# Gather ring widened from 16 to 32 slots, with the raw edge arrays moved into the ring's memory

A Trainium2 kernel in raw Bass, reviewed for correctness before it was run.

## The reference

~~~python
import numpy as np
import jax
import jax.numpy as jnp
def _softmax(x, axis=-1):
    return jax.nn.softmax(x, axis=axis)
def _gelu(x):
    return jax.nn.gelu(x, approximate=True)
def _silu(x):
    return jax.nn.silu(x)
def _sigmoid(x):
    return jax.nn.sigmoid(x)
def _layernorm(x, axis=-1, eps=1e-05):
    m = jnp.mean(x, axis=axis, keepdims=True)
    v = jnp.var(x, axis=axis, keepdims=True)
    return (x - m) / jnp.sqrt(v + eps)
def _scatter_add(tgt, idx, src, axis=0):
    return tgt.at[idx].add(src)
def _segment_sum(src, seg, n):
    return jax.ops.segment_sum(src, seg, n)
kernel_name = 'mk_gnn_resnorm_d1_gnn_r8_704003'
def setup_inputs(seed: int=0):
    np.random.seed(seed)
    _w = jnp.asarray
    def _rec_inputs():
        import jax
        import jax.numpy as jnp
        _gk = jax.random.key(seed)
        x = -0.0003713 + 1 * jax.random.normal(jax.random.fold_in(_gk, 1), (6250, 256), jnp.float32)
        src = jax.random.randint(jax.random.fold_in(_gk, 2), (200000,), 0, 6250, jnp.int32)
        dst = jnp.minimum((6250 * jax.random.uniform(jax.random.fold_in(_gk, 3), (200000,)) ** 2.0).astype(jnp.int32), 49999)
        _o = jnp.argsort(dst, stable=True)
        src = src[_o]
        dst = dst[_o]
        edge_type_8 = jax.random.randint(jax.random.fold_in(_gk, 12), (200000,), 0, 8, jnp.int32)
        return (x, src, dst, edge_type_8)
    x, src, dst, edge_type_8 = _rec_inputs()
    def _L0_gnn_setup():
        import jax, jax.numpy as jnp
        import numpy as np
        N_NODES = 6250
        N_EDGES = 37500
        N_REL = 8
        D = 256
        N_LAYERS = 3
        def _rgcn_layer(x, W, root, bias, src, dst, seg):
            agg = jax.ops.segment_sum(x[src], seg, num_segments=N_REL * N_NODES)
            agg = agg.reshape(N_REL, N_NODES, -1)
            return jnp.einsum('rnd,rde->ne', agg, W) + x @ root + bias
        key = jax.random.key(seed)
        k1, k2, k3, k4, k5 = jax.random.split(key, 5)
        x = jax.random.normal(k1, (N_NODES, D), dtype=jnp.float32)
        scale = 1.0 / np.sqrt(D)
        weights = jax.random.normal(k2, (N_LAYERS, N_REL, D, D), dtype=jnp.float32) * scale
        roots = jax.random.normal(k3, (N_LAYERS, D, D), dtype=jnp.float32) * scale
        biases = jnp.zeros((N_LAYERS, D), dtype=jnp.float32)
        edge_index = jax.random.randint(k4, (2, N_EDGES), 0, N_NODES, dtype=jnp.int64)
        edge_type = jax.random.randint(k5, (N_EDGES,), 0, N_REL, dtype=jnp.int64)
        return {'x': x, 'weights': weights, 'roots': roots, 'biases': biases, 'edge_index': edge_index, 'edge_type': edge_type}
    _L0_gnn_all = _L0_gnn_setup()
    _L0_gnn_in = {k: v for k, v in _L0_gnn_all.items() if k in ('weights', 'roots', 'biases')}
    del _L0_gnn_all
    return {'x': x, 'src': src, 'dst': dst, 'edge_type_8': edge_type_8, 'L0_gnn_weights': _L0_gnn_in['weights'], 'L0_gnn_roots': _L0_gnn_in['roots'], 'L0_gnn_biases': _L0_gnn_in['biases']}
def reference(x, src, dst, edge_type_8, L0_gnn_weights, L0_gnn_roots, L0_gnn_biases):
    import jax
    import jax.numpy as jnp
    def _L0_gnn_ref(x, weights, roots, biases, edge_index, edge_type):
        import jax, jax.numpy as jnp
        import numpy as np
        N_NODES = 6250
        N_EDGES = 37500
        N_REL = 8
        D = 256
        N_LAYERS = 3
        def _rgcn_layer(x, W, root, bias, src, dst, seg):
            agg = jax.ops.segment_sum(x[src], seg, num_segments=N_REL * N_NODES)
            agg = agg.reshape(N_REL, N_NODES, -1)
            return jnp.einsum('rnd,rde->ne', agg, W) + x @ root + bias
        src, dst = (edge_index[0], edge_index[1])
        seg = edge_type * N_NODES + dst
        h = x
        for l in range(N_LAYERS - 1):
            h = jax.nn.relu(_rgcn_layer(h, weights[l], roots[l], biases[l], src, dst, seg))
        h = jax.nn.sigmoid(_rgcn_layer(h, weights[-1], roots[-1], biases[-1], src, dst, seg))
        return h
    edge_index = jnp.stack([src, dst])
    x = _layernorm(x + _L0_gnn_ref(x, L0_gnn_weights, L0_gnn_roots, L0_gnn_biases, edge_index, edge_type_8), axis=-1)
    return x
_drawn_inputs = setup_inputs
def setup_inputs(seed=0):
    import zlib
    import numpy as np
    out = dict(_drawn_inputs(seed))
    spreads = {'L0_gnn_biases': (0.0, 0.1)}
    factors = {}
    for name, (base, spread) in spreads.items():
        noise = np.random.default_rng([zlib.crc32(name.encode()), seed]).standard_normal(out[name].shape)
        drawn = base * np.exp(spread * noise) if base else spread * noise
        out[name] = jnp.asarray(drawn.astype(out[name].dtype))
    for name, factor in factors.items():
        out[name] = (out[name] * factor).astype(out[name].dtype)
    return out
~~~

## The kernel before

This version passed the check below.

~~~python
import concourse.bass as bass
from concourse import mybir
from contextlib import ExitStack
F32 = mybir.dt.float32
I32 = mybir.dt.int32
ALU = mybir.AluOpType
ACT = mybir.ActivationFunctionType
AXX = mybir.AxisListType.X
ds = bass.ds
P = 128
SLOTS = 16
PAIRS = SLOTS // 2
LOG_PAIRS = PAIRS.bit_length() - 1
PLAN = 8
COLS = 512
NO_NODE = float(1 << 20)
FAR = 2048.0
def relational_graph_layers(nc, x, src, dst, edge_type, weights, roots, biases, out):
    N, D = x.shape
    E = src.shape[0]
    L, R = weights.shape[0], weights.shape[1]
    T = -(-N // P)
    LAST = N - (T - 1) * P
    C = -(-E // P)
    CB = -(-(C + SLOTS + 3) // P)
    CP = CB * P
    FULL = E // P
    FB = FULL // P
    KD = D // P
    RD = R * D
    YG = RD // COLS
    HG = YG // 2
    EPS = 1e-5
    ctx = ExitStack()
    with ctx:
        def sb(name, shape, dt=F32):
            return ctx.enter_context(nc.sbuf_tensor(name, shape, dt))
        def sem(name):
            return ctx.enter_context(nc.semaphore(name))
        ytab = [nc.dram_tensor(f"ytab{i}", (T * P, RD), F32).ap() for i in range(2)]
        yrow = [y.rearrange("n (r e) -> (n r) e", e=D) for y in ytab]
        w_sb = sb("w_sb", [P, L, KD, RD])
        root_sb = sb("root_sb", [P, L, KD, D])
        bias_sb = sb("bias_sb", [1, L * D])
        hroot = sb("hroot", [P, T, D])
        rows_t = sb("rows_t", [P, CP], I32)
        dst_t = sb("dst_t", [P, CP])
        node_no = sb("node_no", [P, T * P])
        ident = sb("ident", [P, P])
        ones = sb("ones", [P, P])
        nought = sb("nought", [1, D], mybir.dt.bfloat16)
        bias_all = sb("bias_all", [P, L, D])
        eps = sb("eps", [P, 1])
        plan = sb("plan", [1, (T + 1) * PLAN], I32)
        gath = sb("gath", [P, SLOTS, D])
        gath_flat = gath[:, :, :].rearrange("p s d -> p (s d)")
        rowslot = sb("rowslot", [P, SLOTS], I32)
        hot = sb("hot", [P, 4, P])
        xin = sb("xin", [P, 2, D])
        h_sb = sb("h_sb", [P, D])
        s_sb = sb("s_sb", [P, D])
        h_t = sb("h_t", [P, 2, KD, P])
        ystage = sb("ystage", [P, RD])
        stats = sb("stats", [P, 6])
        mv = sb("mv", [P, 2])
        std = sb("std", [P, 1])
        rstd = sb("rstd", [P, 1])
        z_sb = sb("z_sb", [P, D])
        o_sb = sb("o_sb", [P, D])
        src_r = sb("src_r", [P, CP], I32)
        typ_r = sb("typ_r", [P, CP], I32)
        dst_r = sb("dst_r", [P, CP], I32)
        late = w_sb[:, 1:3, :, :].rearrange("p l k n -> p (l k n)")
        rows_f = late[:, 0:CP]
        dst_f = late[:, CP:2 * CP]
        dst_v = late[:, 2 * CP:3 * CP]
        spread_hi = dst_v
        reach_lo = rows_f
        reach = dst_f
        spread = late[:, 3 * CP:4 * CP]
        chunk_no = gath_flat[:, 0:CP]
        part_no = sb("part_no", [P, 1])
        lo = sb("lo", [P, 1])
        hi = sb("hi", [P, 1])
        dlow = sb("dlow", [P, CB])
        dhigh = sb("dhigh", [P, CB])
        tri = sb("tri", [P, P])
        shift = sb("shift", [P, P])
        v = {name: sb(name, [P, 1]) for name in (
            "last_1", "from_end", "first_far", "first", "last", "is_window", "is_last", "first_quad",
            "last_quad", "quads", "same", "many", "share", "end", "end_up", "start", "twice")}
        vi = {name: sb(name, [P, 1], I32) for name in ("i0", "i1", "i2", "i3", "i4", "i5")}
        part_1 = sb("part_1", [P, 1])
        next_quad = sb("next_quad", [P, 1])
        counts = sb("counts", [P, 2])
        plan_c = sb("plan_c", [P, PLAN], I32)
        bank = [ctx.enter_context(nc.psum_tensor(f"bank{i}", [P, COLS], F32)) for i in range(8)]
        acc = bank[0]
        ps_t = [bank[1], bank[7]]
        ps_r = bank[2]
        ps_y = bank[3:3 + YG]
        consts_pool = sem("consts_pool")
        pads = sem("pads")
        edges_in = sem("edges_in")
        w0_in = sem("w0_in")
        late_in = sem("late_in")
        dve_step = sem("dve_step")
        edge_rows = sem("edge_rows")
        tr_ready = sem("tr_ready")
        tr_taken = sem("tr_taken")
        spread_ready = sem("spread_ready")
        span_ready = sem("span_ready")
        span_taken = sem("span_taken")
        steps_ready = sem("steps_ready")
        sum_ready = sem("sum_ready")
        plan_ready = sem("plan_ready")
        plan_in = sem("plan_in")
        x_in = [sem(f"x_in{i}") for i in range(2)]
        xt_done = sem("xt_done")
        ht_copied = sem("ht_copied")
        r_ready = sem("r_ready")
        r_taken = sem("r_taken")
        y_ready = sem("y_ready")
        y_taken = sem("y_taken")
        y_stored = [sem(f"y_stored{i}") for i in range(2)]
        slots_free = sem("slots_free")
        rows_ready = sem("rows_ready")
        gathered = [sem(f"gathered{i}") for i in range(SLOTS)]
        arrived = sem("arrived")
        hot_ready = sem("hot_ready")
        acc_ready = sem("acc_ready")
        acc_taken = sem("acc_taken")
        sig_done = sem("sig_done")
        res_in = sem("res_in")
        stats_done = sem("stats_done")
        std_done = sem("std_done")
        o_ready = sem("o_ready")
        norm_step = sem("norm_step")
        z_ready = sem("z_ready")
        h_ready = sem("h_ready")
        sum_done = sem("sum_done")
        bias_ready = sem("bias_ready")
        bias_taken = sem("bias_taken")
        res_done = sem("res_done")
        bn_done = sem("bn_done")
        o_stored = sem("o_stored")
        block = ctx.enter_context(nc.Block())
        def edge_view(a):
            return a[0:FB * P * P].rearrange("(b p e) -> p b e", p=P, e=P)
        MOST = T * CP // 2
        def planned(eng, t, k, least=0, most=MOST):
            return eng.value_load(plan[0:1, ds(t * PLAN + k, 1)], min_val=least, max_val=most)
        def window(eng, t):
            return planned(eng, t, 0), planned(eng, t, 1, 2), planned(eng, t, 2, 0, C // 2), planned(eng, t, 3)
        def totals(eng):
            end = planned(eng, T, 1, PAIRS)
            return end, end + planned(eng, T, 3)
        def column(c, n=1):
            return ds(nc.s_assert_within(c, 0, CP - n, skip_runtime_bounds_check_because=(
                "a window's steps end at most SLOTS + 1 chunks past its last chunk")), n)
        @block.sync
        def _(sp):
            sp.wait_ge(pads, 1)
            for raw, given in ((src_r, src), (typ_r, edge_type), (dst_r, dst)):
                sp.dma_start(raw[:, 0:FB * P].rearrange("p (b e) -> p b e", e=P),
                             edge_view(given)).then_inc(edges_in, 16)
                sp.dma_start(raw[0:FULL - FB * P, FB * P:(FB + 1) * P],
                             given[FB * P * P:FULL * P].rearrange("(p e) -> p e", e=P)).then_inc(edges_in, 16)
                sp.dma_start(raw[FULL - FB * P:FULL - FB * P + 1, FB * P:FB * P + E - FULL * P],
                             given[FULL * P:E].rearrange("(p e) -> p e", p=1)).then_inc(edges_in, 16)
            sp.dma_start(xin[:, 0, :], x[0:P, :]).then_inc(x_in[0], 16)
            sp.dma_start(w_sb[:, 0, :, :].rearrange("p k (r e) -> p k r e", e=D)[:, 0],
                         weights[0, :, 0:P, :].rearrange("r k e -> k r e")).then_inc(w0_in, 16)
            sp.dma_start(w_sb[:, 0, :, :].rearrange("p k (r e) -> p k r e", e=D)[:, 1],
                         weights[0, :, P:D, :].rearrange("r k e -> k r e")).then_inc(w0_in, 16)
            for l in range(L):
                sp.dma_start(root_sb[:, l, :, :], roots[l].rearrange("(k p) e -> p k e", p=P)).then_inc(w0_in, 16)
            sp.dma_start(bias_sb[:, :], biases.rearrange("(a l) e -> a (l e)", a=1)).then_inc(w0_in, 16)
            sp.dma_start(xin[:, 1, :], x[P:2 * P, :]).then_inc(x_in[1], 16)
            with sp.Fori(2, T - 2, 2) as t:
                for i in range(2):
                    sp.wait_ge(xt_done, t + i - 1)
                    sp.dma_start(xin[:, i, :], x[ds((t + i) * P, P), :]).then_inc(x_in[i], 16)
            sp.wait_ge(xt_done, T - 2)
            sp.dma_start(xin[0:LAST, 0, :], x[(T - 1) * P:N, :]).then_inc(x_in[0], 16)
            sp.wait_ge(plan_ready, 1)
            sp.dma_start(plan[0:1, :].rearrange("a (t k) -> a t k", k=PLAN), plan_c[0:T + 1, :]).then_inc(plan_in, 16)
            for l in range(1, L):
                for k in range(KD):
                    sp.dma_start(w_sb[:, l, k, :].rearrange("p (r e) -> p r e", e=D),
                                 weights[l, :, k * P:(k + 1) * P, :].rearrange("r k e -> k r e")).then_inc(late_in, 16)
            sp.wait_ge(plan_in, 16)
            total, _ = totals(sp)
            for l in range(L):
                with sp.Fori(0, total, PAIRS) as s:
                    landed = sp.snap((total * l + s) * 2 + 16)
                    for i in range(SLOTS):
                        sp.wait_ge(gathered[i], landed)
                        if i % 2:
                            sp.sem_inc(arrived, 1)
        @block.gpsimd
        def _(pool):
            pool.iota(part_no[:, :], [[0, 1]], base=0, channel_multiplier=1,
                      allow_small_or_imprecise_dtypes=True).then_inc(consts_pool, 1)
            pool.iota(node_no[:, :], [[1, T * P]], base=0, channel_multiplier=0,
                      allow_small_or_imprecise_dtypes=True).then_inc(consts_pool, 1)
            pool.iota(chunk_no, [[1, CP]], base=1, channel_multiplier=0,
                      allow_small_or_imprecise_dtypes=True).then_inc(consts_pool, 1)
            pool.wait_ge(plan_in, 16)
            total, _ = totals(pool)
            for l in range(L):
                pool.wait_ge(y_stored[0], 16 * T * (l + 1))
                pool.wait_ge(y_stored[1], 16 * T * (l + 1))
                with pool.Fori(0, total, PAIRS) as s:
                    quads = pool.snap((total * l + s) >> 1)
                    for i in range(SLOTS):
                        if i % 4 == 0:
                            pool.wait_ge(rows_ready, quads + (i // 4 + 1))
                            pool.nop(nofuse=True)
                        pool.indirect_dma_start(
                            out=gath[:, i, :], out_offset=None, in_=yrow[l % 2],
                            in_offset=bass.IndirectOffsetOnAxis(ap=rowslot[:, i:i + 1], axis=0),
                        ).then_inc(gathered[i], 16)
        @block.scalar
        def _(act):
            def h_t_copy(n, i, again=True):
                act.wait_ge(xt_done, n + 1)
                if again:
                    act.wait_ge(y_ready, (n - 1) * YG)
                nc.scalar.copy(h_t[:, i, :, :].rearrange("p k m -> p (k m)"),
                               ps_t[i][:, 0:D]).then_inc(ht_copied, 1)
            def y_take(n, again=True):
                act.wait_ge(r_ready, n + 1)
                nc.scalar.copy(hroot[:, ds(n, 1), :], ps_r[:, 0:D]).then_inc(r_taken, 1)
                for half in range(2):
                    if again:
                        act.wait_ge(y_stored[half], n * 16)
                    for k in range(half * HG, (half + 1) * HG):
                        act.wait_ge(y_ready, n * YG + (k + 1))
                        nc.scalar.copy(ystage[:, k * COLS:(k + 1) * COLS], ps_y[k][:, :]).then_inc(y_taken, 1)
                    y_store(n, n, half, ytab[0])
            def y_store(n, t, half, table):
                act.wait_ge(y_taken, n * YG + (half + 1) * HG)
                w = HG * COLS
                act.dma_start(table[ds(t * P, P), half * w:(half + 1) * w],
                              ystage[:, half * w:(half + 1) * w]).then_inc(y_stored[half], 16)
            h_t_copy(0, 0, False)
            h_t_copy(1, 1, False)
            y_take(0, False)
            with act.Fori(1, T - 3, 2) as t:
                h_t_copy(t + 1, 0)
                y_take(t)
                h_t_copy(t + 2, 1)
                y_take(t + 1)
            h_t_copy(T - 1, 0)
            for t in (T - 2, T - 1):
                y_take(t)
            act.wait_ge(plan_in, 16)
            _, steps = totals(act)
            def name_rows(l, t):
                first, end, chunk, twice = window(act, t)
                new = planned(act, t, 4)
                used = act.snap(steps * l + twice + 2)
                with act.Fori(new, end, 2) as g:
                    act.wait_ge(slots_free, g + used)
                    nc.scalar.copy(rowslot[:, ds((g & (PAIRS - 2)) * 2, 4)],
                                   rows_t[:, column((chunk + (g - first)) * 2, 4)]).then_inc(rows_ready, 1)
            for l in range(L - 1):
                def store_both(t):
                    for half in range(2):
                        y_store((l + 1) * T + t, t, half, ytab[(l + 1) % 2])
                name_rows(l, 0)
                name_rows(l, 1)
                with act.Fori(2, T) as t:
                    name_rows(l, t)
                    store_both(t - 2)
                store_both(T - 2)
                store_both(T - 1)
            def last_steps(t):
                def at(lag):
                    return not isinstance(t, int) or 0 <= t - lag < T
                if at(1):
                    rows = LAST if isinstance(t, int) and t - 1 == T - 1 else P
                    if not isinstance(t, int) or t >= 2:
                        act.wait_ge(stats_done, t - 1)
                    act.dma_start(xin[0:rows, 0, :], x[ds((t - 1) * P, rows), :]).then_inc(res_in, 16)
                    act.wait_ge(sum_done, t)
                    nc.scalar.activation(hroot[:, ds(t - 1, 1), :], hroot[:, ds(t - 1, 1), :],
                                         ACT.Sigmoid).then_inc(sig_done, 1)
                if at(2):
                    act.wait_ge(stats_done, t - 1)
                    nc.scalar.activation(std[:, :], mv[:, 1:2], ACT.Sqrt, bias=eps[:, 0:1]).then_inc(std_done, 1)
                if at(3):
                    rows = LAST if isinstance(t, int) and t - 3 == T - 1 else P
                    act.wait_ge(o_ready, t - 2)
                    act.dma_start(out[ds((t - 3) * P, rows), :], o_sb[0:rows, :]).then_inc(o_stored, 16)
            for t in range(4):
                name_rows(L - 1, t)
                last_steps(t)
            with act.Fori(4, T) as t:
                name_rows(L - 1, t)
                last_steps(t)
            for t in range(T, T + 3):
                last_steps(t)
            act.wait_ge(o_stored, 16 * T)
        @block.vector
        def _(dve):
            chain = [0]
            def link(made):
                chain[0] += 1
                made.then_inc(dve_step, 1)
                dve.wait_ge(dve_step, chain[0])
            V = nc.vector
            V.memset(src_r[:, FB * P:CP], 0)
            V.memset(typ_r[:, FB * P:CP], 0)
            V.memset(rowslot[:, :], 0)
            V.memset(ones[:, :], 1.0)
            V.memset(nought[:, :], 0.0)
            V.memset(plan_c[:, :], 0)
            V.memset(eps[:, :], EPS)
            link(V.memset(dst_r[:, FB * P:CP], int(NO_NODE)))
            dve.sem_inc(pads, 1)
            dve.wait_ge(consts_pool, 3)
            V.tensor_scalar(ident[:, :], node_no[:, 0:P], part_no[:, 0:1], None, ALU.is_equal)
            V.tensor_scalar(tri[:, :], node_no[:, 0:P], part_no[:, 0:1], None, ALU.is_ge)
            V.tensor_scalar(lo[:, :], part_no[:, :], float(P), None, ALU.mult)
            V.tensor_scalar(hi[:, :], part_no[:, :], float(P), float(P), ALU.mult, ALU.add)
            V.tensor_scalar(v["is_window"][:, :], part_no[:, :], float(T), None, ALU.is_lt)
            V.tensor_scalar(v["is_last"][:, :], part_no[:, :], float(T - 1), None, ALU.is_ge)
            link(V.tensor_scalar(part_1[:, :], part_no[:, :], 1.0, None, ALU.add))
            V.tensor_scalar(shift[:, :], node_no[:, 0:P], part_1[:, 0:1], None, ALU.is_equal)
            dve.wait_ge(edges_in, 9 * 16)
            V.scalar_tensor_tensor(rows_f, src_r[:, :], float(R), typ_r[:, :], ALU.mult, ALU.add)
            link(V.tensor_copy(dst_f, dst_r[:, :]))
            dve.sem_inc(edge_rows, 1)
            link(V.scalar_tensor_tensor(dst_v, dst_f, NO_NODE / 2, dst_f, ALU.is_lt, ALU.mult))
            by_chunk = "p (b e) -> p b e"
            V.tensor_reduce(dlow[:, :], dst_f.rearrange(by_chunk, e=P), AXX, ALU.min)
            link(V.tensor_reduce(dhigh[:, :], dst_v.rearrange(by_chunk, e=P), AXX, ALU.max))
            for end, made in ((dlow, spread), (dhigh, spread_hi)):
                V.tensor_tensor(made.rearrange(by_chunk, e=P), ident[:, :].unsqueeze(1).broadcast_to([P, CB, P]),
                                end[:, :].unsqueeze(2).broadcast_to([P, CB, P]), ALU.mult).then_inc(spread_ready, 1)
            for i, to in enumerate((rows_t, dst_t)):
                for b in range(4):
                    dve.wait_ge(tr_ready, 4 * i + b + 1)
                    w = min(COLS, CP - b * COLS)
                    V.tensor_copy(to[:, b * COLS:b * COLS + w], bank[4 * i + b][:, 0:w]).then_inc(tr_taken, 1)
            for b in range(4):
                dve.wait_ge(span_ready, b + 1)
                w = min(COLS, CP - b * COLS)
                V.tensor_scalar(reach_lo[:, b * COLS:b * COLS + w], bank[b][:, 0:w], hi[:, 0:1], None,
                                ALU.is_lt).then_inc(span_taken, 1)
            dve.wait_ge(span_taken, 4)
            for b in range(4):
                dve.wait_ge(span_ready, b + 5)
                w = min(COLS, CP - b * COLS)
                V.scalar_tensor_tensor(reach[:, b * COLS:b * COLS + w], bank[4 + b][:, 0:w], lo[:, 0:1],
                                       reach_lo[:, b * COLS:b * COLS + w], ALU.is_ge, ALU.mult).then_inc(span_taken, 1)
            dve.wait_ge(span_taken, 8)
            link(V.tensor_tensor(reach_lo, reach, chunk_no, ALU.mult))
            link(V.tensor_reduce(v["last_1"][:, :], reach_lo, AXX, ALU.max))
            link(V.tensor_scalar(spread, chunk_no, -1.0, FAR + 1, ALU.mult, ALU.add))
            link(V.tensor_tensor(reach_lo, reach, spread, ALU.mult))
            link(V.tensor_reduce(v["from_end"][:, :], reach_lo, AXX, ALU.max))
            link(V.tensor_scalar(v["first_far"][:, :], v["from_end"][:, :], -1.0, FAR, ALU.mult, ALU.add))
            link(V.tensor_scalar(v["first"][:, :], v["first_far"][:, :], float(C - 1), None, ALU.min))
            link(V.scalar_tensor_tensor(v["last"][:, :], v["last_1"][:, :], -1.0, v["first"][:, :], ALU.add, ALU.max))
            V.tensor_copy(vi["i0"][:, :], v["first"][:, :])
            link(V.tensor_copy(vi["i1"][:, :], v["last"][:, :]))
            V.tensor_scalar(vi["i2"][:, :], vi["i0"][:, :], 2, None, ALU.arith_shift_right)
            link(V.tensor_scalar(vi["i3"][:, :], vi["i1"][:, :], 2, None, ALU.arith_shift_right))
            V.tensor_copy(v["first_quad"][:, :], vi["i2"][:, :])
            link(V.tensor_copy(v["last_quad"][:, :], vi["i3"][:, :]))
            link(V.tensor_scalar(next_quad[:, :], v["last_quad"][:, :], 1.0, None, ALU.add))
            dve.sem_inc(steps_ready, 1)
            link(V.tensor_tensor(v["many"][:, :], next_quad[:, :], v["first_quad"][:, :], ALU.subtract))
            link(V.tensor_tensor(v["quads"][:, :], v["many"][:, :], v["is_window"][:, :], ALU.mult))
            dve.wait_ge(sum_ready, 1)
            link(V.scalar_tensor_tensor(v["same"][:, :], v["first_quad"][:, :], 1.0, acc[:, 0:1], ALU.add, ALU.is_equal))
            link(V.scalar_tensor_tensor(counts[:, 1:2], v["quads"][:, :], 2.0, v["same"][:, :], ALU.is_ge, ALU.mult))
            link(V.tensor_tensor(counts[:, 0:1], v["quads"][:, :], counts[:, 1:2], ALU.subtract))
            dve.sem_inc(steps_ready, 1)
            dve.wait_ge(sum_ready, 2)
            V.tensor_scalar(v["end"][:, :], acc[:, 2:3], 2.0, None, ALU.mult)
            V.tensor_scalar(plan_c[:, 3:4], acc[:, 3:4], 2.0, None, ALU.mult)
            V.tensor_scalar(v["twice"][:, :], counts[:, 0:1], 2.0, None, ALU.mult)
            link(V.tensor_scalar(v["share"][:, :], counts[:, 1:2], 2.0, None, ALU.mult))
            link(V.tensor_tensor(v["start"][:, :], v["end"][:, :], v["twice"][:, :], ALU.subtract))
            V.tensor_copy(plan_c[:, 4:5], v["start"][:, :])
            V.tensor_tensor(plan_c[:, 0:1], v["start"][:, :], v["share"][:, :], ALU.subtract)
            V.tensor_scalar(plan_c[:, 2:3], v["first_quad"][:, :], 2.0, None, ALU.mult)
            link(V.tensor_scalar(vi["i4"][:, :], v["end"][:, :], float(PAIRS - 1), None, ALU.add))
            link(V.tensor_scalar(vi["i5"][:, :], vi["i4"][:, :], LOG_PAIRS, LOG_PAIRS, ALU.arith_shift_right, ALU.arith_shift_left))
            link(V.tensor_tensor(v["end_up"][:, :], vi["i5"][:, :], v["end"][:, :], ALU.subtract))
            link(V.tensor_tensor(v["many"][:, :], v["end_up"][:, :], v["is_last"][:, :], ALU.mult))
            link(V.tensor_tensor(plan_c[:, 1:2], v["many"][:, :], v["end"][:, :], ALU.add))
            dve.sem_inc(plan_ready, 1)
            dve.wait_ge(plan_in, 16)
            _, steps = totals(dve)
            def one_hots(l, t):
                first, end, chunk, twice = window(dve, t)
                used = dve.snap(steps * l + twice + (PAIRS - 1))
                nodes = dve.snap(t * P)
                with dve.Fori(first, end, 2) as g:
                    c = dve.snap((chunk + (g - first)) * 2)
                    wanted = [dve.snap(g + used + j) for j in range(2)]
                    of = [c, dve.snap(c + 2)]
                    for j in range(2):
                        dve.wait_ge(slots_free, wanted[j])
                        V.tensor_tensor(hot[:, 2 * j:2 * j + 2, :],
                                        node_no[:, ds(nodes, P)].unsqueeze(1).broadcast_to([P, 2, P]),
                                        dst_t[:, column(of[j], 2)].unsqueeze(2).broadcast_to([P, 2, P]),
                                        ALU.is_equal).then_inc(hot_ready, 1)
            def flat(ap):
                return ap.rearrange("p a d -> p (a d)")
            def layer_sum(l, t, to):
                dve.wait_ge(acc_ready, l * T + t + 1)
                V.tensor_tensor(s_sb[:, :], acc[:, 0:D], flat(hroot[:, ds(t, 1), :]), ALU.add).then_inc(acc_taken, 1)
                dve.wait_ge(acc_taken, l * T + t + 1)
                return V.tensor_tensor(to, s_sb[:, :], bias_all[:, l, :], ALU.add)
            def next_h(l, t):
                layer_sum(l, t, z_sb[:, :]).then_inc(z_ready, 1)
                dve.wait_ge(z_ready, l * T + t + 1)
                V.tensor_scalar(h_sb[:, :], z_sb[:, :], 0.0, None, ALU.max).then_inc(h_ready, 1)
            def empty_products(n, t):
                dve.wait_ge(r_ready, n + 1)
                V.tensor_copy(flat(hroot[:, ds(t, 1), :]), ps_r[:, 0:D]).then_inc(r_taken, 1)
                for half in range(2):
                    dve.wait_ge(y_stored[half], n * 16)
                    for k in range(half * HG, (half + 1) * HG):
                        dve.wait_ge(y_ready, n * YG + (k + 1))
                        V.tensor_copy(ystage[:, k * COLS:(k + 1) * COLS], ps_y[k][:, :]).then_inc(y_taken, 1)
            def h_t_copy(n):
                dve.wait_ge(xt_done, n + 1)
                V.tensor_copy(h_t[:, 0, :, :].rearrange("p k m -> p (k m)"), ps_t[0][:, 0:D]).then_inc(ht_copied, 1)
            dve.wait_ge(bias_ready, 1)
            V.tensor_copy(bias_all[:, 0, :], bank[0][:, 0:D])
            V.tensor_copy(bias_all[:, 1, :], bank[0][:, D:2 * D])
            V.tensor_copy(bias_all[:, 2, :], ps_t[1][:, 0:D]).then_inc(bias_taken, 1)
            for l in range(L - 1):
                def n(t):
                    return (l + 1) * T + t
                one_hots(l, 0)
                next_h(l, 0)
                h_t_copy(n(0))
                with dve.Fori(1, T) as t:
                    one_hots(l, t)
                    next_h(l, t)
                    empty_products(n(t) - 1, t - 1)
                    h_t_copy(n(t))
                empty_products(n(T - 1), T - 1)
            def last_steps(t):
                def at(lag):
                    return not isinstance(t, int) or 0 <= t - lag < T
                if at(0):
                    layer_sum(L - 1, t, flat(hroot[:, ds(t, 1), :])).then_inc(sum_done, 1)
                if at(2):
                    dve.wait_ge(std_done, t - 1)
                    if not isinstance(t, int) or t >= 3:
                        dve.wait_ge(o_stored, 16 * (t - 2))
                    V.reciprocal(rstd[:, :], std[:, :]).then_inc(norm_step, 1)
                    dve.wait_ge(norm_step, t - 1)
                    V.tensor_scalar(o_sb[:, :], z_sb[:, :], mv[:, 0:1],
                                    rstd[:, 0:1], ALU.subtract, ALU.mult).then_inc(o_ready, 1)
                if at(1):
                    dve.wait_ge(sig_done, t)
                    dve.wait_ge(res_in, 16 * t)
                    if not isinstance(t, int) or t >= 2:
                        dve.wait_ge(o_ready, t - 1)
                    V.tensor_tensor(z_sb[:, :], hroot[:, ds(t - 1, 1), :].rearrange("p a d -> p (a d)"),
                                    xin[:, 0, :], ALU.add).then_inc(res_done, 1)
                    dve.wait_ge(res_done, t)
                    V.bn_stats(stats[:, :], z_sb[:, :]).then_inc(bn_done, 1)
                    dve.wait_ge(bn_done, t)
                    dve.nop(nofuse=True)
                    V.bn_aggr(mv[:, :], stats[:, :]).then_inc(stats_done, 1)
            for t in range(3):
                one_hots(L - 1, t)
                last_steps(t)
            with dve.Fori(3, T) as t:
                one_hots(L - 1, t)
                last_steps(t)
            for t in range(T, T + 2):
                last_steps(t)
        @block.tensor
        def _(pe):
            mm = nc.tensor.matmul
            pe.sem_inc(slots_free, PAIRS)
            pe.wait_ge(edge_rows, 1)
            for i, given in enumerate((rows_f, dst_f)):
                for b in range(CB):
                    made = nc.tensor.transpose(bank[4 * i + b // 4][:, (b % 4) * P:(b % 4 + 1) * P],
                                               given[:, b * P:(b + 1) * P], ident[:, :])
                    if b % 4 == 3 or b == CB - 1:
                        made.then_inc(tr_ready, 1)
            pe.wait_ge(tr_taken, 8)
            for i, given in enumerate((spread, spread_hi)):
                pe.wait_ge(spread_ready, i + 1)
                for b in range(4):
                    w = min(COLS, CP - b * COLS)
                    mm(bank[4 * i + b][:, 0:w], lhsT=ones[:, :], rhs=given[:, b * COLS:b * COLS + w],
                       start=True, stop=True).then_inc(span_ready, 1)
            pe.wait_ge(span_taken, 8)
            pe.wait_ge(w0_in, 16 * (KD + L + 1))
            def transposed(given, i):
                for k in range(KD):
                    made = nc.tensor.transpose(ps_t[i][:, k * P:(k + 1) * P], given[:, k * P:(k + 1) * P], ident[:, :])
                made.then_inc(xt_done, 1)
            def x_tile(n, i, again=True):
                pe.wait_ge(x_in[i], 8 * (n - i) + 16)
                if again:
                    pe.wait_ge(ht_copied, n - 1)
                transposed(xin[:, i, :], i)
            def products(n, i, l, again=True):
                pe.wait_ge(ht_copied, n + 1)
                if again:
                    pe.wait_ge(r_taken, n)
                for k in range(KD):
                    made = mm(ps_r[:, 0:D], lhsT=h_t[:, i, k, :], rhs=root_sb[:, l, k, :],
                              start=(k == 0), stop=(k == KD - 1))
                made.then_inc(r_ready, 1)
                for g in range(YG):
                    if again:
                        pe.wait_ge(y_taken, n * YG + (g + 1 - YG))
                    for k in range(KD):
                        made = mm(ps_y[g][:, :], lhsT=h_t[:, i, k, :], rhs=w_sb[:, l, k, g * COLS:(g + 1) * COLS],
                                  start=(k == 0), stop=(k == KD - 1))
                    made.then_inc(y_ready, 1)
            x_tile(0, 0, False)
            x_tile(1, 1, False)
            products(0, 0, 0, False)
            pe.wait_ge(steps_ready, 1)
            mm(acc[:, 0:1], lhsT=shift[:, :], rhs=next_quad[:, :], start=True, stop=True).then_inc(sum_ready, 1)
            x_tile(2, 0)
            products(1, 1, 0)
            x_tile(3, 1)
            products(2, 0, 0)
            pe.wait_ge(steps_ready, 2)
            mm(acc[:, 2:4], lhsT=tri[:, :], rhs=counts[:, :], start=True, stop=True).then_inc(sum_ready, 1)
            with pe.Fori(3, T - 3, 2) as t:
                x_tile(t + 1, 0)
                products(t, 1, 0)
                x_tile(t + 2, 1)
                products(t + 1, 0, 0)
            x_tile(T - 1, 0)
            products(T - 2, 1, 0)
            products(T - 1, 0, 0)
            pe.wait_ge(plan_in, 16)
            mm(bank[0][:, 0:2 * D], lhsT=ones[0:1, :], rhs=bias_sb[0:1, 0:2 * D], start=True, stop=True)
            mm(ps_t[1][:, 0:D], lhsT=ones[0:1, :], rhs=bias_sb[0:1, 2 * D:3 * D],
               start=True, stop=True).then_inc(bias_ready, 1)
            pe.wait_ge(bias_taken, 1)
            total, steps = totals(pe)
            def add_steps(l, t):
                first, end, chunk, twice = window(pe, t)
                mm(acc[:, 0:D], lhsT=nought[0:1, 0:P], rhs=nought[0:1, :], start=True, stop=False)
                step = pe.snap(steps * l + twice)
                before = pe.snap(total * l + 2)
                with pe.Fori(first, end, 2) as g:
                    at = pe.snap((g & (PAIRS - 2)) * (2 * D))
                    of = [at] + [pe.snap(at + i * D) for i in range(1, 4)]
                    wanted = [pe.snap(g + step + (j + 1)) for j in range(2)]
                    pe.wait_ge(arrived, g + before)
                    for i in range(4):
                        if i % 2 == 0:
                            pe.wait_ge(hot_ready, wanted[i // 2])
                        made = mm(acc[:, 0:D], lhsT=hot[:, i, :], rhs=gath_flat[:, ds(of[i], D)],
                                  start=False, stop=False)
                        if i % 2:
                            made.then_inc(slots_free, 1)
                mm(acc[:, 0:D], lhsT=nought[0:1, 0:P], rhs=nought[0:1, :], start=False, stop=True).then_inc(acc_ready, 1)
            def transpose_h(l, t):
                pe.wait_ge(h_ready, l * T + t + 1)
                transposed(h_sb, 0)
            for l in range(L - 1):
                def n(t):
                    return (l + 1) * T + t
                add_steps(l, 0)
                transpose_h(l, 0)
                if l == 0:
                    pe.wait_ge(late_in, 16 * (L - 1) * KD)
                with pe.Fori(1, T) as t:
                    add_steps(l, t)
                    products(n(t) - 1, 0, l + 1)
                    transpose_h(l, t)
                products(n(T - 1), 0, l + 1)
            add_steps(L - 1, 0)
            with pe.Fori(1, T) as t:
                pe.wait_ge(acc_taken, (L - 1) * T + t)
                add_steps(L - 1, t)
_INS = ['x', 'src', 'dst', 'edge_type_8', 'L0_gnn_weights', 'L0_gnn_roots', 'L0_gnn_biases']
def kernel(**inputs):
    import numpy as _np
    import concourse.bacc as _bacc
    from concourse import mybir as _mybir
    from concourse.bass_utils import run_bass_kernel_spmd as _run
    nc = _bacc.Bacc("TRN2", target_bir_lowering=False, num_devices=1)
    arrays, args = {}, []
    for name in _INS:
        a = _np.ascontiguousarray(inputs[name])
        arrays[f"in_{name}"] = a
        args.append(nc.dram_tensor(f"in_{name}", a.shape, _mybir.dt.from_np(a.dtype), kind="ExternalInput").ap())
    out = nc.dram_tensor("out_0", inputs['x'].shape, _mybir.dt.float32, kind="ExternalOutput").ap()
    relational_graph_layers(nc, *args, out)
    r = _run(nc, [arrays], core_ids=[0])
    return r.results[0]["out_0"]
~~~

## The change

The version deepens the ring of gathered source rows from 16 to 32 slots, so that more indirect DMAs are in flight ahead of the matmuls that sum them. To pay for the larger `gath`, the raw edge arrays `src_r`, `typ_r` and `dst_r` lose their own SBUF tensors. They become int32 views of `gath_flat` beside `chunk_no`, since all of them are needed only before the first gather. The loops, masks and rounding of the plan follow through `SLOTS`, `PAIRS` and `LOG_PAIRS`.

~~~diff
--- before.py
+++ after.py
@@ -7,9 +7,9 @@
 ACT = mybir.ActivationFunctionType
 AXX = mybir.AxisListType.X
 ds = bass.ds
 P = 128
-SLOTS = 16
+SLOTS = 32
 PAIRS = SLOTS // 2
 LOG_PAIRS = PAIRS.bit_length() - 1
 PLAN = 8
 COLS = 512
@@ -66,11 +66,8 @@
         std = sb("std", [P, 1])
         rstd = sb("rstd", [P, 1])
         z_sb = sb("z_sb", [P, D])
         o_sb = sb("o_sb", [P, D])
-        src_r = sb("src_r", [P, CP], I32)
-        typ_r = sb("typ_r", [P, CP], I32)
-        dst_r = sb("dst_r", [P, CP], I32)
         late = w_sb[:, 1:3, :, :].rearrange("p l k n -> p (l k n)")
         rows_f = late[:, 0:CP]
         dst_f = late[:, CP:2 * CP]
         dst_v = late[:, 2 * CP:3 * CP]
@@ -78,8 +75,9 @@
         reach_lo = rows_f
         reach = dst_f
         spread = late[:, 3 * CP:4 * CP]
         chunk_no = gath_flat[:, 0:CP]
+        src_r, typ_r, dst_r = (gath_flat[:, i * CP:(i + 1) * CP].bitcast(I32) for i in range(1, 4))
         part_no = sb("part_no", [P, 1])
         lo = sb("lo", [P, 1])
         hi = sb("hi", [P, 1])
         dlow = sb("dlow", [P, CB])
~~~

## The check

The check is the build for the chip, then a run in the instruction-level simulator with its race detector on. The run must end, and the outputs must be finite and agree with the reference within bounds. The ways it can end:

A. it passes
B. a data race: two accesses to the same memory (SBUF, PSUM or DRAM) that nothing orders, a PSUM bank conflict among them
C. a semaphore race: a wait that different increments can meet, or an increment or clear that is not ordered with a wait and can change what the wait sees
D. deadlock or hang: instructions wait on each other for ever, whether the build finds the cycle, the simulator stops, or the run times out
E. NaN or inf turns up in an output or on the way
F. wrong values: finite, but they differ from the reference by more than the check allows
G. a read of memory that was never written or still holds another tile's data, or an access out of bounds
H. the build refuses the kernel: no space, an operand or instruction that the hardware rules do not allow, or a check of the builder such as low-precision accumulation
I. the chip stops the program with an error

## The review, before the run

Sizes: N=6250, D=256 and E=200000 give T=49 and C=1563. CB is ceil(1598/128)=13, as before, so CP=1664.

**Space.** `gath` grows by 16384 bytes per partition and `rowslot` by 64. The three raw arrays give back 3·6656=19968. The total falls from about 209 KB to about 205.5 KB, below the roughly 208 KiB (212992 bytes) usable. There are about 78 semaphores, 32 of them `gathered`.

**Aliases in `gath_flat`.** It has 8192 columns. `chunk_no` takes 0..1663 and the raw arrays take 1664..6655, so they are disjoint and inside. Both dtypes have four bytes, so the bitcast keeps the shape.

**Order of the aliases.** The vector engine memsets the tails, then `pads` releases the sync loads, and `edges_in` at 9·16 releases the reads. Those reads end well before `dve.sem_inc(plan_ready, 1)`. The gathers that overwrite the memory wait on `plan_in`, whose DMA follows `plan_ready`. That chain already protected `chunk_no`. Safe.

**Ring indices.** `(g & (PAIRS - 2)) * (2 * D)` reaches 14·512, and the fourth read ends at column 8192. `rowslot` reaches 28+4=32. Both fit.

**Padding steps.** The end is rounded up to 16 pairs. The last real quad ends at chunk 1564, and at most 28 more chunks give 1592, below CP. Padded columns hold row 0 and `NO_NODE`, so they add zero.

**Slot reuse.** `pe.sem_inc(slots_free, PAIRS)` starts the count at 16. `name_rows` waits for `g + used`, with 2 in `used`, so pairs g-16 and g-15 must be consumed first. `one_hots` uses `PAIRS - 1`, which keeps the two-pair `hot` buffer safe. Both scale.

**Gather counts.** Each trip on the pool engine covers 16 pairs, or 8 quads. `quads = (total * l + s) >> 1` advances by 8, and `i // 4 + 1` runs 1..8. This matches `rows_ready`.

**Arrival counts.** This is the place that deserves the least trust. Each gather does `.then_inc(gathered[i], 16)`, once per slot per trip. The sync engine waits with `landed = sp.snap((total * l + s) * 2 + 16)` inside `sp.Fori(0, total, PAIRS)`.

With PAIRS=8, s rises by 8 and `landed` by 16 per trip, which equals the increment. With PAIRS=16, s rises by 16 and `landed` by 32. The factor 2 is really 16 / PAIRS written as a constant, and it did not follow the change.

Trip by trip in layer 0:
- Trip 0 has s=0 and `landed`=16. All 32 slots land and `arrived` reaches 16.
- The tensor engine consumes pairs 0..15. `slots_free` becomes 32 plus any repeated shared steps.
- The scalar engine names pairs 16..31 and the second round of gathers brings every `gathered[i]` to 32.
- Trip 1 has s=16 and `landed`=48. No `gathered[i]` is above 32.

A third gather on slot 0 would supply 48, but it needs pair 32 named. Naming it needs `slots_free >= 32 + twice + 2`, that is, 34 plus the shared steps. The tensor engine can have supplied only 32 plus those steps, because `pe.wait_ge(arrived, g + before)` stops it at g=16 with `arrived` at 16. Sync waits for gathers, the gathers for row names, the names for free slots, the slots for matmuls, and the matmuls for `arrived` from sync.

The plan has at least 782 pairs, rounded to at least 784, so the loop makes about 49 trips and trip 1 is certainly reached. Nothing else increments `gathered`.

**Earlier failures.** The build has little to object to beyond the bitcast of a slice. Up to trip 1 every access to the ring is ordered, so no race or unwritten read should come first. Numerics are unchanged.

Chances: A 2%, B 2%, C 1%, D 91%, E 0%, F 1%, G 1%, H 2%, I 0%.

Forecast: D

## The result

The version deadlocked.

~~~text
DeadlockException: Deadlock detected!
simulate(): machine quiescent with 5 timeline(s) still parked — deadlock:
  core 0 I-135: parked on SemWait { wait: SyncWait { sync_type: semaphore, id: 128, ant_name: Some("gathered0"), wait_mode: sem_ge_reg, wait_value: None, wait_reg: Some("SP_tmp_131") }, receive_overhead_ns: 0 }
  core 0 I-343: parked on SemWait { wait: SyncWait { sync_type: semaphore, id: 127, ant_name: Some("rows_ready"), wait_mode: sem_ge_reg, wait_value: None, wait_reg: Some("Pool_tmp_340") }, receive_overhead_ns: 8 }
  core 0 I-4166: parked on SemWait { wait: SyncWait { sync_type: semaphore, id: 126, ant_name: Some("slots_free"), wait_mode: sem_ge_reg, wait_value: None, wait_reg: Some("Activation_tmp_987") }, receive_overhead_ns: 4 }
  core 0 I-4279: parked on SemWait { wait: SyncWait { sync_type: semaphore, id: 126, ant_name: Some("slots_free"), wait_mode: sem_ge_reg, wait_value: None, wait_reg: Some("DVE_tmp_2248") }, receive_overhead_ns: 11 }
  core 0 I-4363: parked on SemWait { wait: SyncWait { sync_type: semaphore, id: 160, ant_name: Some("arrived"), wait_mode: sem_ge_reg, wait_value: None, wait_reg: Some("PE_tmp_3415") }, receive_overhead_ns: 12 }
  Core 0: PE waits for SP, SP waits for PL, PL waits for ACT, ACT waits for PE.
  The program has branches, so an instruction said to be still to come may never run.
  Core 0: PE is stuck at I-4363 (FusedRegOps, just before kernel.py:565): arrived (Sem160) is 16 and must be >= 18. SP I-135 (EventSemaphore) adds 1 on each pass of its loop, and SP is stuck in that loop at I-135; 47 more instructions would add to it.
  Core 0: SP is stuck at I-135 (EventSemaphore): gathered0 (Sem128) is 32 and must be >= 48. PL I-346 (DMACopy, kernel.py:218) adds 16 on each pass of its loop, and PL is stuck in that loop at I-343; 2 more instructions would add to it.
  Core 0: PL is stuck at I-343 (EventSemaphore, just before kernel.py:218): rows_ready (Sem127) is 16 and must be >= 17. ACT I-990 (TensorCopy, kernel.py:264) adds 1 on each pass of its loop, and ACT is stuck in that loop at I-4166; 10 more instructions would add to it.
  Core 0: ACT is stuck at I-4166 (FusedRegOps, just before kernel.py:264): slots_free (Sem126) is 32 and must be >= 34. PE I-3438 (Matmult, kernel.py:565) adds 1 on each pass of its loop, and PE is stuck in that loop at I-4363; 11 more instructions would add to it.
[cut]
~~~

## The repair

A later version passed the same check. Against the failing version:

~~~diff
--- before.py
+++ after.py
@@ -191,7 +191,7 @@
             total, _ = totals(sp)
             for l in range(L):
                 with sp.Fori(0, total, PAIRS) as s:
-                    landed = sp.snap((total * l + s) * 2 + 16)
+                    landed = sp.snap((total * l + s) * (16 // PAIRS) + 16)
                     for i in range(SLOTS):
                         sp.wait_ge(gathered[i], landed)
                         if i % 2:
~~~

## Why

**The lines.** The change sets `SLOTS = 32`, so `PAIRS` becomes 16. One line of the sync engine still carries a number that fits only 8 pairs: `landed = sp.snap((total * l + s) * 2 + 16)`.

It sits in `with sp.Fori(0, total, PAIRS) as s:`. The pool engine issues one gather per slot per trip, and each does `.then_inc(gathered[i], 16)`. After trip n of layer 0 (counting from 0), every `gathered[i]` ends at 16·(n+1).

With PAIRS=8, `s` is 8n and `landed` is 16n+16, which agrees. With PAIRS=16, `s` is 16n and `landed` is 32n+16. The two agree only at n=0.

**Order of events in layer 0.**
1. Trip 0 of sync waits for 16 on all 32 slots. Its `sp.sem_inc(arrived, 1)` on every odd slot brings `arrived` to 16.
2. The tensor engine consumes 16 pairs. With the initial `pe.sem_inc(slots_free, PAIRS)`, `slots_free` becomes 32.
3. The scalar engine names pairs 0 to 31, which is 16 quads, so `rows_ready` is 16. The pool engine's second trip brings `gathered0` to 32.
4. Trip 1 of sync has `s`=16 and wants 16·2+16=48.

**The four waits, each in code order.** In every stream the wait stands before the increment that the next engine needs.
- Sync: the wait on `gathered[i]` precedes `sp.sem_inc(arrived, 1)`. The report says 32, wanted 48.
- Pool: the wait on `rows_ready` precedes the gather. At `s`=32, `quads` is 16 and the first wait is for 17. The report says 16, wanted 17.
- Scalar: the wait on `slots_free` precedes the copy that increments `rows_ready`. At `g`=32, with `twice` zero in window 0, it wants 34. The report says 32, wanted 34.
- Tensor: `pe.wait_ge(arrived, g + before)` precedes the matmul that increments `slots_free`. At `g`=16 it wants 18. The report says 16, wanted 18.

So the tensor engine waits for sync, sync for pool, pool for scalar, and scalar for the tensor engine, as the tool states. The vector engine is also parked on `slots_free`, but the printed cycle does not include it. Its values are cut off; by the code, `g`=18 needs 18+15=33 against 32.

**The repair.** It changes one line: `* 2` becomes `* (16 // PAIRS)`. For 16 pairs the factor is 1, so `landed` rises by 16 per trip, exactly what one gather adds. At trip 1 it asks for 32, which is already there.

Across layers the term `total * l` also fits. `total` is a multiple of PAIRS, and each slot receives `total / 16` gathers of 16 per layer.

This is a cure. The wait now names the full increment of the trip whose data the tensor engine is about to read, no less and no more.

**What has nothing to do with it.** The removed `src_r`, `typ_r` and `dst_r` tensors and their `bitcast(I32)` views of `gath_flat` stay in the repaired version, and it passes. So does `SLOTS = 32`. The ring masks, `LOG_PAIRS` and the `rows_ready` and `slots_free` counts follow `PAIRS` and needed no edit.

**Not settled.** No timing is shown, so nothing says whether the deeper ring is faster. The repaired factor is right only where `PAIRS` divides 16. At `PAIRS`=32 it would be 0 and the wait would stay at `total * l`-free 16, too weak after the first trip (not run).

## On a chip

Yes, a chip should hang too: the waits cannot be met by any timing, since each slot gets only 16 per gather and the ring allows no third gather before `arrived` passes 16. This rests on the code; the Trainium skill's page "Debugging Trainium Hangs" names an unsatisfiable set of semaphore waits as a cause of kernel hangs, which end in an execute timeout. No chip run is shown.

## The review in hindsight

The review was right about the letter, the line and the cycle. The step that decided it was to put the rise of the wait beside the rise of the count for the new constant: "s rises by 16 and `landed` by 32. The factor 2 is really 16 / PAIRS written as a constant, and it did not follow the change."

It then asked whether the ring could run far enough ahead to supply the missing 16. It worked out that the third gather on slot 0 needs pair 32 named, that naming it needs `slots_free` at 34 plus the shared steps, and that the count can reach only 32 plus those steps. The report gives the same values: 48 against 32, 34 against 32, and `arrived` at 16. That second step matters, because an excessive wait deadlocks only if no later increment can reach it.

The most visible part of the edit was the aliasing of the edge arrays. The review closed it by the `plan_ready` and `plan_in` chain that already protected `chunk_no`, and the repaired run agrees.

## What to carry to other kernels

When a ring's depth changes, recompute for every semaphore how much is added and how much the wait rises over the same stretch of work, here one pass over the ring; a difference between the two needs a reason. Look for bare numbers that were a ratio of the old depth, such as the 2 here for 16 / PAIRS. Check the second trip as well as the first, since a wrong slope can agree at trip 0, as here. Where a wait asks for too much, follow the ring to see whether any later increment can reach it before the waiter must move.
